# A change to a kernel

A Trainium2 kernel in Tile for eight cores. Each change is traced through the code before it is run; then its result is given, and at the end why.

## The reference

~~~python
import numpy as np
import jax
import jax.numpy as jnp
def _softmax(x, axis=-1):
    return jax.nn.softmax(x, axis=axis)
def _gelu(x):
    return jax.nn.gelu(x, approximate=True)
def _silu(x):
    return jax.nn.silu(x)
def _sigmoid(x):
    return jax.nn.sigmoid(x)
def _layernorm(x, axis=-1, eps=1e-5):
    m = jnp.mean(x, axis=axis, keepdims=True)
    v = jnp.var(x, axis=axis, keepdims=True)
    return (x - m) / jnp.sqrt(v + eps)
def _scatter_add(tgt, idx, src, axis=0):
    return tgt.at[idx].add(src)
def _segment_sum(src, seg, n):
    return jax.ops.segment_sum(src, seg, n)
kernel_name = 'mk_conv_seq_d2_conv_nchw256_398648'
def setup_float32(seed: int = 0):
    np.random.seed(seed)
    _w = jnp.asarray
    def _rec_inputs():
        import jax
        import jax.numpy as jnp
        _gk = jax.random.key(0)
        x = -0.0002928 + 1 * jax.random.normal(jax.random.fold_in(_gk, 1), (16, 256, 32, 32), jnp.float32)
        return x
    x = _rec_inputs()
    def _L0_conv_setup():
        import jax, jax.numpy as jnp
        import numpy as np
        NUM_CH = 256
        NUM_HEAD = 4
        D_K = 64
        key = jax.random.key(0)
        k1, k2, k3, k4, k5 = jax.random.split(key, 5)
        B, C, H, W = (16, NUM_CH, 32, 32)
        proj_out = NUM_HEAD * D_K * 3
        s_in = 1.0 / np.sqrt(C)
        s_hd = 1.0 / np.sqrt(NUM_HEAD * D_K)
        return {'x': jax.random.normal(k1, (B, C, H, W), dtype=jnp.float32), 'Wp': jax.random.uniform(k2, (proj_out, C), jnp.float32, -s_in, s_in), 'bp': jax.random.uniform(k3, (proj_out,), jnp.float32, -s_in, s_in), 'Wo': jax.random.uniform(k4, (C, NUM_HEAD * D_K), jnp.float32, -s_hd, s_hd), 'bo': jax.random.uniform(k5, (C,), jnp.float32, -s_hd, s_hd)}
    _L0_conv_all = _L0_conv_setup()
    _L0_conv_in = {k: v for k, v in _L0_conv_all.items() if k in ('Wp', 'bp', 'Wo', 'bo', )}
    del _L0_conv_all
    def _L1_conv_setup():
        import jax, jax.numpy as jnp
        import numpy as np
        EPS = 1e-05
        GROUPS = 8
        def group_norm(x, w, b):
            B, C, H, W = x.shape
            xg = x.reshape(B, GROUPS, C // GROUPS, H, W)
            mu = xg.mean(axis=(2, 3, 4), keepdims=True)
            var = xg.var(axis=(2, 3, 4), keepdims=True)
            xn = ((xg - mu) * jax.lax.rsqrt(var + EPS)).reshape(B, C, H, W)
            return xn * w[None, :, None, None] + b[None, :, None, None]
        key = jax.random.key(0)
        ks = jax.random.split(key, 6)
        B, C, H, W = (32, 256, 32, 32)
        x = jax.random.normal(ks[0], (B, C, H, W), dtype=jnp.float32)
        norm_w = jnp.ones((C,), dtype=jnp.float32)
        norm_b = jnp.zeros((C,), dtype=jnp.float32)
        qkv_w = jax.random.normal(ks[1], (3 * C, C), dtype=jnp.float32) * C ** (-0.5)
        proj_w = jax.random.normal(ks[2], (C, C), dtype=jnp.float32) * C ** (-0.5)
        proj_b = jnp.zeros((C,), dtype=jnp.float32)
        return {'x': x, 'norm_w': norm_w, 'norm_b': norm_b, 'qkv_w': qkv_w, 'proj_w': proj_w, 'proj_b': proj_b}
    _L1_conv_all = _L1_conv_setup()
    _L1_conv_in = {k: v for k, v in _L1_conv_all.items() if k in ('norm_w', 'norm_b', 'qkv_w', 'proj_w', 'proj_b', )}
    del _L1_conv_all
    return {
        "x": x,
        "L0_conv_Wp": _L0_conv_in["Wp"],
        "L0_conv_bp": _L0_conv_in["bp"],
        "L0_conv_Wo": _L0_conv_in["Wo"],
        "L0_conv_bo": _L0_conv_in["bo"],
        "L1_conv_norm_w": _L1_conv_in["norm_w"],
        "L1_conv_norm_b": _L1_conv_in["norm_b"],
        "L1_conv_qkv_w": _L1_conv_in["qkv_w"],
        "L1_conv_proj_w": _L1_conv_in["proj_w"],
        "L1_conv_proj_b": _L1_conv_in["proj_b"],
    }
def reference_float32(x, L0_conv_Wp, L0_conv_bp, L0_conv_Wo, L0_conv_bo, L1_conv_norm_w, L1_conv_norm_b, L1_conv_qkv_w, L1_conv_proj_w, L1_conv_proj_b):
    import jax
    import jax.numpy as jnp
    def _L0_conv_ref(x, Wp, bp, Wo, bo):
        import jax, jax.numpy as jnp
        import numpy as np
        NUM_CH = 256
        NUM_HEAD = 4
        D_K = 64
        B, C, H, W = x.shape
        scale = D_K ** (-0.5)
        xt = x.reshape(B, C, H * W).transpose(0, 2, 1)
        qkv = xt @ Wp.T + bp
        qkv = qkv.reshape(B, -1, NUM_HEAD, 3 * D_K)
        q, k, v = jnp.split(qkv, 3, axis=-1)
        attn = jnp.einsum('bihd,bjhd->bijh', q, k) * scale
        attn = jax.nn.softmax(attn, axis=2)
        res = jnp.einsum('bijh,bjhd->bihd', attn, v)
        res = res.reshape(B, -1, NUM_HEAD * D_K)
        res = res @ Wo.T + bo
        res = res + xt
        return res.transpose(0, 2, 1).reshape(B, C, H, W)
    def _L1_conv_ref(x, norm_w, norm_b, qkv_w, proj_w, proj_b):
        import jax, jax.numpy as jnp
        import numpy as np
        EPS = 1e-05
        GROUPS = 8
        def group_norm(x, w, b):
            B, C, H, W = x.shape
            xg = x.reshape(B, GROUPS, C // GROUPS, H, W)
            mu = xg.mean(axis=(2, 3, 4), keepdims=True)
            var = xg.var(axis=(2, 3, 4), keepdims=True)
            xn = ((xg - mu) * jax.lax.rsqrt(var + EPS)).reshape(B, C, H, W)
            return xn * w[None, :, None, None] + b[None, :, None, None]
        B, C, H, W = x.shape
        N = H * W
        h = group_norm(x, norm_w, norm_b)
        qkv = jnp.einsum('oc,bchw->bohw', qkv_w, h)
        q, k, v = jnp.split(qkv, 3, axis=1)
        q = q.reshape(B, C, N).transpose(0, 2, 1)
        k = k.reshape(B, C, N)
        v = v.reshape(B, C, N).transpose(0, 2, 1)
        attn = jnp.einsum('bnc,bcm->bnm', q, k) * C ** (-0.5)
        attn = jax.nn.softmax(attn, axis=-1)
        out = jnp.einsum('bnm,bmc->bnc', attn, v)
        out = out.transpose(0, 2, 1).reshape(B, C, H, W)
        proj = jnp.einsum('oc,bchw->bohw', proj_w, out) + proj_b[None, :, None, None]
        return x + proj
    def _gn(v, G=32, eps=1e-5):
        B_, C_, H_, W_ = v.shape
        g = v.reshape(B_, G, C_ // G, H_, W_)
        m = jnp.mean(g, axis=(2, 3, 4), keepdims=True)
        s = jnp.var(g, axis=(2, 3, 4), keepdims=True)
        return ((g - m) / jnp.sqrt(s + eps)).reshape(v.shape)
    def _ln_c(v, eps=1e-6):
        m = jnp.mean(v, axis=1, keepdims=True)
        s = jnp.var(v, axis=1, keepdims=True)
        return (v - m) / jnp.sqrt(s + eps)
    def _ln_t(v, eps=1e-5):
        m = jnp.mean(v, axis=-1, keepdims=True)
        s = jnp.var(v, axis=-1, keepdims=True)
        return (v - m) / jnp.sqrt(s + eps)
    def _to_tokens(v):
        B_, C_, H_, W_ = v.shape
        return v.reshape(B_, C_, H_ * W_).transpose(0, 2, 1)
    def _from_tokens(t, like):
        B_, C_, H_, W_ = like.shape
        return t.transpose(0, 2, 1).reshape(B_, C_, H_, W_)
    x = _L0_conv_ref(x, L0_conv_Wp, L0_conv_bp, L0_conv_Wo, L0_conv_bo)
    x = _L1_conv_ref(x, L1_conv_norm_w, L1_conv_norm_b, L1_conv_qkv_w, L1_conv_proj_w, L1_conv_proj_b)
    return x
_drawn_inputs = setup_float32
def setup_float32(seed=0):
    import zlib
    import numpy as np
    out = dict(_drawn_inputs(seed))
    spreads = {'L1_conv_norm_w': (1.0, 0.2), 'L1_conv_norm_b': (0.0, 0.1), 'L1_conv_proj_b': (0.0, 0.1)}
    factors = {'L0_conv_Wp': 3.265}
    for name, (base, spread) in spreads.items():
        noise = np.random.default_rng([zlib.crc32(name.encode()), seed]).standard_normal(out[name].shape)
        drawn = base * np.exp(spread * noise) if base else spread * noise
        out[name] = jnp.asarray(drawn.astype(out[name].dtype))
    for name, factor in factors.items():
        out[name] = (out[name] * factor).astype(out[name].dtype)
    return out
def setup_inputs():
    return {k: jnp.asarray(v).astype(jnp.bfloat16) for k, v in setup_float32(0).items()}
def reference(**inputs):
    out = reference_float32(**{k: v.astype(jnp.float32) for k, v in inputs.items()})
    return jax.tree.map(lambda v: v.astype(jnp.bfloat16), out)
~~~

## The kernel

This version passes the check below. Parts that the changes do not touch are left out, as marked.

~~~python
import concourse.bass as bass
import concourse.tile as tile
from concourse import libnrt, masks, mybir
BF = mybir.dt.bfloat16
F32 = mybir.dt.float32
ACT = mybir.ActivationFunctionType
ALU = mybir.AluOpType
ET = mybir.EngineType
C, N = 256, 1024
NS = 2
NCORES = 8
QB = 256
# ... lines 13 to 16 left out
    def __init__(self, name, prio, pe, emit=None, deps=(), mode="f", slot=None, nslot=1, ev=(), alloc=None, uses=()):
        self.name, self.prio, self.pe, self.emit, self.deps = name, prio, pe, emit, list(deps)
        self.mode, self.slot, self.nslot, self.ev = mode, slot, nslot, list(ev)
        self.alloc, self.uses = alloc, list(uses)
class Sched:
# ... lines 22 to 25 left out
        self.make_slot = make_slot
# ... lines 27 to 37 left out
    def add(self, *a, **k):
        t = Task(*a, **k)
        assert t.name not in self.tasks and t.name not in self.done, t.name
        self.tasks[t.name] = t
# ... lines 42 to 69 left out
    def run(self):
        while self.tasks:
# ... lines 72 to 85 left out
            _, _, e, t = cand[0]
# ... lines 87 to 90 left out
    def issue(self, t, e):
        ps = None
# ... lines 93 to 120 left out
        for stage in t.ev:
            opts, fn = stage[0], stage[1]
            base = chain if len(stage) > 2 else end
# ... lines 124 to 129 left out
            _, eng, f = best
# ... lines 131 to 142 left out
def kernel(tc, ins, outs):
# ... lines 144 to 147 left out
    with ExitStack() as ctx:
        const = ctx.enter_context(tc.sbuf_pool(name="const", bufs=1))
# ... lines 150 to 153 left out
        obuf = ctx.enter_context(tc.sbuf_pool(name="ob", bufs=1))
        ps_s = ctx.enter_context(tc.psum_pool(name="ps_s", bufs=3))
        ps_m = ctx.enter_context(tc.psum_pool(name="ps_m", bufs=2))
        wraw = const.tile([128, 6, 256], BF, name="wraw")
        wpv = ins["L0_conv_Wp"].rearrange("(b p) c -> p b c", p=128)
        bqr = const.tile([2, 2, 64], BF, name="bqr")
        bpv = ins["L0_conv_bp"].rearrange("(p h t d) -> t p h d", p=2, h=2, t=3, d=64)
        vr = const.tile([8, 128], BF, name="vr")
# ... lines 162 to 165 left out
        xs = {}
        for s in range(NS):
            xv = x[bass.ds(pid + NCORES * s, 1)].rearrange("b (t p) h w -> p (b t) (h w)", p=128)
            for qh in range(2):
                xt = const.tile([128, 2, 512], BF, name=f"x{s}{qh}")
                xs[s, qh] = xt
                nc.sync.dma_start(out=xt[:], in_=xv[:, :, 512 * qh : 512 * qh + 512])
        ident = const.tile([128, 128], BF, name="ident")
        masks.make_identity(nc, ident[:])
        nc.gpsimd.dma_start(out=vr[0:2, :].rearrange("p (h d) -> p h d", h=2), in_=bpv[2])
        for i, nm in enumerate(["L0_conv_bo", "L1_conv_norm_w", "L1_conv_norm_b"]):
            nc.gpsimd.dma_start(out=vr[2 + 2 * i : 4 + 2 * i, :], in_=ins[nm].rearrange("(t p) -> t p", p=128))
        woraw = const.tile([128, 2, 256], BF, name="woraw")
        nc.gpsimd.dma_start(out=woraw[:], in_=ins["L0_conv_Wo"].rearrange("(t p) c -> p t c", p=128))
        p1raw = const.tile([128, 2, 256], BF, name="p1raw")
        nc.gpsimd.dma_start(out=p1raw[:], in_=ins["L1_conv_proj_w"].rearrange("(t p) c -> p t c", p=128))
        w1raw = const.tile([128, 6, 256], BF, name="w1raw")
        nc.gpsimd.dma_start(out=w1raw[:], in_=ins["L1_conv_qkv_w"].rearrange("(t p) c -> p t c", p=128))
        pbrep = const.tile([128, 256], BF, name="pbrep")
        nc.gpsimd.dma_start(out=pbrep[:], in_=ins["L1_conv_proj_b"][:].partition_broadcast(128))
        warm = const.tile([128, 512], BF, name="warm")
        nc.vector.memset(warm[:], 0.0)
        gmask = const.tile([128, 128], F32, name="gmask")
        nc.vector.memset(gmask[:], 0.0)
        for g in range(4):
            nc.vector.memset(gmask[32 * g : 32 * g + 32, 32 * g : 32 * g + 32], 1.0 / 32.0)
        neghalf = const.tile([128, 2], F32, name="neghalf")
        nc.vector.memset(neghalf[:], -0.5)
        vecf = const.tile([128, 8], F32, name="vecf")
        bqf = const.tile([128, 2], F32, name="bqf")
        bvb = const.tile([128, 2], BF, name="bvb")
        vt = []
        for s in range(NS):
            v_ = const.tile([128, 8, 4, 65], BF, name=f"v{s}")
            nc.vector.memset(v_[:, :, :, 64:65], 1.0)
            vt.append(v_)
        v1t = []
        for s in range(NS):
            v_ = const.tile([128, 8, 257], BF, name=f"v1t{s}")
            nc.vector.memset(v_[:, :, 256:257], 1.0)
            v1t.append(v_)
        WT = const.tile([128, 2, 3, 2, 128], BF, name="WT")
        WoT = const.tile([128, 2, 256], BF, name="WoT")
        GT = const.tile([128, 2, 256], BF, name="GT")
# ... lines 210 to 225 stand in the diff
            if kind == "mb":
                return ps_m.tile([128, 1024], BF, name="mb", tag="m")
            return ps_m.tile([128, 512], F32, name="m", tag="m")
        sc = Sched(make_slot, {"su": 3, "m": 2}, {"p0": 16, "p1": 8})
        def cp(eng, out_, in_):
            if eng == "A":
                nc.scalar.copy(out=out_, in_=in_)
            else:
                nc.vector.tensor_copy(out=out_, in_=in_)
        def asbf(ps):
            return ps[:].bitcast(BF) if hasattr(ps[:], "bitcast") else ps[:]
        def wt_task(p, prio):
            def emit(ps):
                pt = asbf(ps)
                wt_task.pt = pt
                for ct in range(2):
                    for b in range(3):
                        o = 384 * ct + 128 * b
                        nc.tensor.transpose(pt[:, o : o + 128], wraw[:, 3 * p + b, 128 * ct : 128 * ct + 128], ident[:])
            def ev(ct):
                def fn(eng):
                    cp(
                        eng,
                        WT[:, ct, :, p, :].rearrange("p t (h d) -> p t h d", h=2),
                        wt_task.pt[:, 384 * ct : 384 * ct + 384].rearrange("p (h t d) -> p t h d", h=2, t=3),
                    )
                return fn
            sc.add(f"wt{p}", prio, 0.6, emit, [f"dma_wp{p}"], slot="m", ev=[({"D": 0.5}, ev(0)), ({"A": 0.5}, ev(1))])
        def bq_task(prio):
            box = {}
            def emit(ps):
                box["ps"] = asbf(ps)
                nc.tensor.transpose(box["ps"][:, 0:2], bqr[:].rearrange("p a b -> p (a b)"), ident[0:2, 0:2])
            sc.add("bq", prio, 0.07, emit, ["dma_bq"], slot="m", ev=[({"D": 0.15}, lambda eng: cp("D", bqf[:], box["ps"][:, 0:2]))])
        def vr_task(prio):
            box = {}
            def emit(ps):
                box["ps"] = asbf(ps)
                nc.tensor.transpose(box["ps"][:, 0:8], vr[:], ident[0:8, 0:8])
            def ev(eng):
                cp("D", vecf[:], box["ps"][:, 0:8])
                cp("D", bvb[:], box["ps"][:, 0:2])
            sc.add("vr", prio, 0.07, emit, ["dma_vr"], slot="m", ev=[({"D": 0.35}, ev)])
        qT, kT, P0, P1, OnT, y, h, tq = {}, {}, {}, {}, {}, {}, {}, {}
        for s in range(NS):
            for p in range(2):
                for qh in range(2):
                    qT[s, p, qh] = const.tile([128, 512], BF, name=f"q{s}{p}{qh}")
                    kT[s, p, qh] = const.tile([128, 512], BF, name=f"k{s}{p}{qh}")
        def qk_task(s, t, p, qh, prio):
            box = {}
            def emit(ps):
                box["ps"] = ps
                for ct in range(2):
                    nc.tensor.matmul(ps[:], WT[:, ct, t, p, :], xs[s, qh][:, ct, :], start=ct == 0, stop=ct == 1)
            def ev(eng):
                if t == 1:
                    cp(eng, kT[s, p, qh][:], box["ps"][:])
                elif eng == "A":
                    nc.scalar.activation(out=qT[s, p, qh][:], in_=box["ps"][:], func=ACT.Identity, bias=bqf[:, p : p + 1])
                else:
                    nc.vector.tensor_scalar(out=qT[s, p, qh][:], in0=box["ps"][:], scalar1=bqf[:, p : p + 1], scalar2=None, op0=ALU.add)
            deps = [f"wt{p}", f"dma_x{s}{qh}"] + (["bq"] if t == 0 else [])
            sc.add(f"{'qk'[t]}{s}{p}{qh}", prio, 0.53, emit, deps, slot="m", ev=[({"D": 0.6, "A": 0.55}, ev)])
        def v_task(s, k2, prio):
            box = {}
            def emit(ps):
                box["ps"] = ps
                for j in range(2):
                    kt = 2 * k2 + j
# ... lines 296 to 303 left out
            def ev(eng):
                cp(eng, vt[s][:, 2 * k2 : 2 * k2 + 2, :, 0:64], box["ps"][:].rearrange("p (j h d) -> p j h d", j=2, h=4))
            sc.add(f"v{s}{k2}", prio, 0.53, emit, ["wt0", "wt1", f"dma_x{s}{k2 // 2}"], slot="m", ev=[({"D": 0.6, "A": 0.55}, ev)])
        def prep_tasks(prio):
            box = {}
            def eT(ps):
                pt = asbf(ps)
# ... lines 311 to 319 left out
            sc.add(
# ... lines 321 to 325 left out
                slot="m",
                ev=[
# ... lines 328 to 342 left out
            sc.add("prepU", prio, 0.53, eU, ["prepT"], slot="m", ev=[({"D": 0.6, "A": 0.55}, lambda eng: cp(eng, U[:], box["u"][:].rearrange("p (a b) -> p a b", a=2)))])
            def eB(ps):
                box["b"] = ps
                for ct in range(2):
                    for p in range(2):
                        nc.tensor.matmul(ps[:, ct : ct + 1], WoT[:, p, 128 * ct : 128 * ct + 128], bvb[:, p : p + 1], start=p == 0, stop=p == 1)
            sc.add(
# ... lines 350 to 354 left out
                slot="m",
                ev=[({"D": 0.2}, lambda eng: nc.vector.tensor_tensor(out=bo2[:], in0=box["b"][:, 0:2], in1=vecf[:, 2:4], op=ALU.add))],
            )
        def s0_task(s, p, qh, k2, prio):
            box = {}
            def emit(ps):
                box["ps"] = ps
                for i in range(2):
                    kt = 2 * k2 + i
                    for h2 in range(2):
                        nc.tensor.matmul(
                            ps[i][:, h2, :],
                            kT[s, p, kt // 4][64 * h2 : 64 * h2 + 64, 128 * (kt % 4) : 128 * (kt % 4) + 128],
                            qT[s, p, qh][64 * h2 : 64 * h2 + 64, :],
# ... lines 369 to 371 left out
            def ev(i):
                def fn(eng):
                    pu = p0pool.tile([128, 2, 512], BF, name="pu", tag="pu")
                    P0[s, p, qh, 2 * k2 + i] = pu
                    nc.scalar.activation(out=pu[:], in_=box["ps"][i][:], func=ACT.Exp, scale=0.125)
                return fn
            sc.add(
                f"S{s}{p}{qh}{k2}",
                prio,
                0.55,
                emit,
                [f"q{s}{p}{qh}", f"k{s}{p}{k2 // 2}"],
                mode="r",
                slot="su",
                nslot=2,
                ev=[({"A": 0.91}, ev(0)), ({"A": 0.91}, ev(1))],
# ... lines 388 to 391 left out
        def av0_task(s, p, qh, j2, prio):
            box = {}
            def emit(ps):
                o = ps[:, 0:260].rearrange("p (q h d) -> p q h d", q=2, h=2)
                box["o"] = o
                for j in range(2):
                    qt = 2 * j2 + j
                    for h2 in range(2):
                        for kt in range(8):
                            nc.tensor.matmul(
                                o[:, j, h2, :],
                                P0[s, p, qh, kt][:, h2, 128 * qt : 128 * qt + 128],
                                vt[s][:, kt, 2 * p + h2, :],
                                start=kt == 0,
                                stop=kt == 7,
                            )
# ... lines 408 to 414 stand in the diff
                nc.vector.tensor_tensor(
                    out=on[:], in0=o[:, :, :, 0:64], in1=r.unsqueeze(3).to_broadcast([128, 2, 2, 64]), op=ALU.mult
                )
            deps = [f"S{s}{p}{qh}{k}" for k in range(4)] + [f"v{s}{k}" for k in range(4)]
            sc.add(f"av{s}{p}{qh}{j2}", prio, 1.06, emit, deps, slot="m", ev=[({"D": 0.65}, ev)])
        def tr0_task(s, p, qh, prio):
            box = {}
            def emit(ps):
                pt = asbf(ps)
                box["pt"] = pt
                for j in range(4):
                    nc.tensor.transpose(
                        pt[:, 128 * j : 128 * j + 128],
                        onbox[s, p, qh, j // 2][:, j % 2].rearrange("p a b -> p (a b)"),
                        ident[:],
                    )
            def ev(eng):
                t = two.tile([128, 512], BF, name="OnT", tag=f"OnT{p}{qh}")
                OnT[s, p, qh] = t
                cp(eng, t[:], box["pt"][:, 0:512])
            sc.add(f"tr{s}{p}{qh}", prio, 0.3, emit, [f"av{s}{p}{qh}0", f"av{s}{p}{qh}1"], slot="m", ev=[({"D": 0.6, "A": 0.55}, ev)])
        st = {}
        def wo_task(s, ct, qh, prio):
            box = {}
            def emit(ps):
                box["ps"] = ps
                for p in range(2):
                    nc.tensor.matmul(ps[:], WoT[:, p, 128 * ct : 128 * ct + 128], OnT[s, p, qh][:], start=p == 0, stop=p == 1)
            def ev(eng):
                if s not in st:
                    st[s] = two.tile([128, 2, 2, 6], F32, name="st", tag="st")
                yo = xs[s, qh][:, ct, :]
                nc.vector.scalar_tensor_tensor(
                    out=yo, in0=box["ps"][:], scalar=bo2[:, ct : ct + 1], in1=xs[s, qh][:, ct, :], op0=ALU.add, op1=ALU.add
                )
                nc.vector.bn_stats(out=st[s][:, ct, qh, :], in_=yo)
            sc.add(f"wo{s}{ct}{qh}", prio, 0.53, emit, [f"tr{s}0{qh}", f"tr{s}1{qh}", "prepT", "prepB"], slot="m", ev=[({"D": 1.3}, ev)])
        def gn_tasks(s, prio):
            b = {}
            def aggr():
                mv = two.tile([128, 2, 2], F32, name="mv", tag="mv")
                b["mv"] = mv
                for ct in range(2):
                    nc.vector.bn_aggr(out=mv[:, ct, :], in_=st[s][:, ct, :, :])
                tmp = two.tile([128, 2], F32, name="tmp", tag="tmp")
                nc.vector.tensor_tensor(out=tmp[:], in0=mv[:, :, 0], in1=mv[:, :, 0], op=ALU.mult)
                nc.vector.tensor_tensor(out=mv[:, :, 1], in0=mv[:, :, 1], in1=tmp[:], op=ALU.add)
            sc.add(f"gna{s}", prio, 0.0, None, [f"wo{s}{ct}{qh}" for ct in range(2) for qh in range(2)], ev=[({"D": 0.8}, lambda eng: aggr())])
            def emit(ps):
                b["ps"] = ps
                nc.tensor.matmul(ps[:, 0:4], gmask[:], b["mv"][:].rearrange("p a b -> p (a b)"), start=True, stop=True)
            def small(eng):
                g = two.tile([128, 2, 2], F32, name="g", tag="g")
                nc.vector.tensor_copy(out=g[:], in_=b["ps"][:, 0:4].rearrange("p (a b) -> p a b", a=2))
                t2 = two.tile([128, 2], F32, name="t2", tag="t2")
                nc.vector.tensor_tensor(out=t2[:], in0=g[:, :, 0], in1=g[:, :, 0], op=ALU.mult)
                nc.vector.tensor_tensor(out=t2[:], in0=g[:, :, 1], in1=t2[:], op=ALU.subtract)
                nc.vector.tensor_scalar(out=t2[:], in0=t2[:], scalar1=0.0, scalar2=1e-5, op0=ALU.max, op1=ALU.add)
                b["g"], b["t2"] = g, t2
            def powr(eng):
                t3 = two.tile([128, 2], F32, name="t3", tag="t3")
                nc.gpsimd.tensor_tensor(out=t3[:], in0=b["t2"][:], in1=neghalf[:], op=ALU.pow)
                b["t3"] = t3
            sc.add(f"gnb{s}", prio, 0.3, emit, [f"gna{s}"], slot="m", ev=[({"D": 0.8}, small), ({"P": 1.0}, powr, "seq")])
# ... lines 479 to 486 left out
            def hfin(ct):
                def fn(eng):
                    if ct == 0:
                        fin()
                    ab = b["ab"]
                    for qh in range(2):
                        nc.vector.tensor_scalar(
                            out=h[s][:, ct, 512 * qh : 512 * qh + 512],
                            in0=xs[s, qh][:, ct, :],
                            scalar1=ab[:, 0, ct : ct + 1],
                            scalar2=ab[:, 1, ct : ct + 1],
                            op0=ALU.mult,
                            op1=ALU.add,
                        )
                return fn
            sc.add(f"gnh{s}", prio, 0.0, None, [f"gnb{s}", "vr"], ev=[({"D": 1.1}, hfin(0)), ({"D": 0.5}, hfin(1))])
        def tq_ev(s, qh, ct, box):
            def fn(eng):
                if (s, qh) not in tq:
                    tq[s, qh] = two.tile([128, 2, 512], BF, name="tq", tag=f"tq{qh}")
                cp(eng, tq[s, qh][:, ct, :], box["ps"])
            return fn
        def tq_small(s, qh, ct, prio):
            box = {}
            def emit(ps):
# ... lines 512 to 515 left out
        def tq_task(s, qh, prio):
            box = {0: {}, 1: {}}
            def emit(ps):
# ... lines 519 to 523 left out
        def v1_ev(s, k2, box):
            def fn(eng):
                nc.vector.tensor_tensor(
                    out=v1t[s][:, 2 * k2 : 2 * k2 + 2, 0:256],
                    in0=box["ps"].rearrange("p (j c) -> p j c", j=2),
                    in1=pbrep[:].unsqueeze(1).to_broadcast([128, 2, 256]),
                    op=ALU.add,
                )
            return fn
        def v1_mm(s, kt, o):
            for ct in range(2):
                nc.tensor.matmul(o, h[s][:, ct, 128 * kt : 128 * kt + 128], U[:, ct, :], start=ct == 0, stop=ct == 1)
        def v1_small(s, k2, prio):
            box = {}
            def emit(ps):
                box["ps"] = ps[:]
                for j in range(2):
                    v1_mm(s, 2 * k2 + j, ps[:, 256 * j : 256 * j + 256])
            sc.add(f"vv{s}{k2}", prio, 0.53, emit, [f"gnh{s}", "prepU"], slot="m", ev=[({"D": 0.65}, v1_ev(s, k2, box))])
        def v1_task(s, k4, prio):
            box = {0: {}, 1: {}}
            def emit(ps):
                for j in range(4):
                    box[j // 2]["ps"] = ps[:, j // 2, :]
                    v1_mm(s, 4 * k4 + j, ps[:, j // 2, 256 * (j % 2) : 256 * (j % 2) + 256])
            sc.add(f"vv{s}{k4}", prio, 1.06, emit, [f"gnh{s}", "prepU"], slot="su", ev=[({"D": 0.65}, v1_ev(s, 2 * k4 + i, box[i])) for i in range(2)])
        def s1_task(s, qq, k4, prio):
            box = {}
            def emit(ps):
                box["ps"] = ps
                for j in range(4):
                    kt = 4 * k4 + j
                    for ct in range(2):
                        nc.tensor.matmul(
                            ps[:, j // 2, 256 * (j % 2) : 256 * (j % 2) + 256],
                            h[s][:, ct, 128 * kt : 128 * kt + 128],
                            tq[s, qq // 2][:, ct, 256 * (qq % 2) : 256 * (qq % 2) + 256],
# ... lines 561 to 563 left out
            def ev(eng):
                pu = p1pool.tile([128, 4, 256], BF, name="pu1", tag="pu1")
                P1[s, qq, k4] = pu
                nc.scalar.activation(out=pu[:].rearrange("p a b -> p (a b)"), in_=box["ps"][:].rearrange("p a b -> p (a b)"), func=ACT.Exp, scale=0.0625)
            qh = qq // 2
            uses = []
            for qt in (2 * qq, 2 * qq + 1):
                uses += [f"aw{s}{qt}1", f"aw{s}{qt}0"] if (s, qq) == (1, 3) else [f"aw{s}{qt}"]
            sc.add(
# ... lines 573 to 575 left out
                emit,
                [f"tq{s}{qh}0", f"tq{s}{qh}1"] if s == 0 else [f"tq{s}{qh}"],
                slot="su",
                ev=[({"A": 0.91}, ev)],
                alloc=("p1", 1),
                uses=uses,
            )
        on1 = {}
        def av1_task(s, qt, prio, part=None):
            box = {}
            qq, j = qt // 2, qt % 2
            lo, hi = {None: (0, 257), 1: (128, 257), 0: (0, 128)}[part]
            w = hi - lo
            sfx = "" if part is None else str(part)
            def emit(ps):
                box["ps"] = ps
# ... lines 592 to 601 stand in the diff
                src = box["ps"][:, 0 : min(hi, 256) - lo]
                if eng == "A":
                    nc.scalar.activation(out=on, in_=src, func=ACT.Copy, scale=r)
                else:
                    nc.vector.tensor_scalar(out=on, in0=src, scalar1=r, scalar2=None, op0=ALU.mult)
            nv = 4 if s == 0 else 2
            deps = [f"T{s}{qq}{k}" for k in range(2)] + [f"vv{s}{k}" for k in range(nv)] + ([f"aw{s}{qt}1"] if part == 0 else [])
            evs = [({"D": 0.15}, ev0)] if part != 0 else []
            sc.add(f"aw{s}{qt}{sfx}", prio, 1.06 * w / 257, emit, deps, slot="m", ev=evs + [({"D": 0.15 + w * 0.001, "A": 0.2 + w * 0.0015}, ev, "seq")])
        chunks = []
        def tr1_task(s, qb, prio, part=None):
            box = {}
            cts = [0, 1] if part is None else [part]
            sfx = "" if part is None else str(part)
            def emit(ps):
                pt = asbf(ps)
                box["pt"] = pt
                for j in range(2):
                    for i, ct in enumerate(cts):
                        d = 256 * i + 128 * j
# ... lines 622 to 641 stand in the diff
                    rows = slice(128 * cts[0], 128 * (cts[0] + n))
                    def dst(b0, nb):
                        v = out[b0 : b0 + nb].rearrange("b c h w -> c b (h w)")[rows, :, qs]
                        if n == 1:
                            return v
# ... lines 647 to 671 stand in the diff
                    for k2 in range(4):
                        s0_task(s, p, qh, k2, b + 0.01 * (8 * p + 4 * qh + k2))
                    for j2 in range(2):
                        av0_task(s, p, qh, j2, b + 1)
                    tr0_task(s, p, qh, b + 0.9)
            for qh in range(2):
# ... lines 678 to 683 stand in the diff
                    v1_small(s, k2, b + 0.2)
            else:
                for k4 in range(2):
                    v1_task(s, k4, b + 0.2)
            for qh in range(2):
                o = b + qh
                if s == 0:
                    for ct in range(2):
                        tq_small(s, qh, ct, o)
                else:
                    tq_task(s, qh, o)
            for qq in range(4):
                o = b + qq
                for k4 in range(2):
                    s1_task(s, qq, k4, o + 0.3)
                parts = [1, 0] if (s, qq) == (1, 3) else [None]
                for k, part in enumerate(parts):
# ... lines 701 to 706 stand in the diff
            nc.scalar.activation(out=actw[:], in_=neghalf[:], func=ACT.Exp)
            wps = make_slot("m")
            for i in range(5):
                nc.tensor.matmul(wps[:], warm[:, 0:128], warm[:], start=True, stop=True)
            sc.t["PE"] = 0.5 + 5 * 0.427
            sc.t["A"] = 2.9
            sc.done.update(dma_wp0=2.6, dma_bq=2.6, dma_wp1=3.5, dma_x00=4.3, dma_x01=5.1, dma_x10=5.9, dma_x11=6.7, dma_vr=7.5, dma_w=9.5)
            wt_task(0, 0)
            bq_task(1)
            wt_task(1, 1)
            for qh in range(2):
                qk_task(0, 1, 0, qh, 2 + qh)
# ... lines 719 to 721 left out
            for k2 in range(4):
                v_task(0, k2, 21)
            vr_task(50)
            prep_tasks(50)
            for qh in range(2):
                qk_task(1, 1, 0, qh, 51)
                qk_task(1, 0, 0, qh, 51)
            for k2 in range(4):
                v_task(1, k2, 52)
            for qh in range(2):
                qk_task(1, 1, 1, qh, 53)
                qk_task(1, 0, 1, qh, 53)
            layer0(0, 20)
            layer0(1, 40)
            layer1(0, 60)
# ... lines 737 to 739 stand in the diff
~~~

## The check

Each version is built for the chip and then run in the instruction-level simulator with its race detector on. The run must end, and the outputs must be finite and agree with the reference within bounds. A version can fail by a data race, a semaphore race, a deadlock, NaN or inf, wrong values, a read of memory that it has not written, or a refusal by the build. The simulator fills memory that was never written with NaN and refuses most reads of bytes that still belong to an earlier tile. Tile gives a tile its slot at its first write; tiles of one tag take their slots in the order in which the code first writes them, while other ready work may be reordered; a deadlock over slots is found when the kernel is built. The race detector takes semaphore waits and drains, with what follows from them, as order. Queue order serves between TensorE's matmuls and transposes, except in the row-tile case below; on another engine it does not order a compute instruction's write after an earlier compute instruction's read, whatever the distance. It also counts as data races, when nothing orders them, two engines on one PSUM bank and 32-partition quadrant, reads included; two matmuls from different row tiles of one tiling mode into one bank and quadrant; and two Pool instructions in which different Q7 cores both read or both write the same 16 partitions, the cores being counted from each operand's start partition. A wait on an engine's compute instruction covers its earlier compute instructions. Most reads of SBUF or PSUM bytes last written under another tensor's name are refused, padding included.

## Change 1, to the kernel above

~~~diff
--- before.py
+++ after.py
@@ -210,16 +210,26 @@
         U = const.tile([128, 2, 256], BF, name="U")
         WpT1 = const.tile([128, 2, 256], BF, name="WpT1")
         bo2 = const.tile([128, 2], F32, name="bo2")
-        rall = const.tile([128, NS, 40], F32, name="rall")
+        NR = NS * 40 - 2
+        rall = const.tile([128, NR], F32, name="rall")
+        last = const.tile([128, QB + 8], BF, name="last")
+        lastr = last[:, QB : QB + 8].bitcast(F32)
+        ones = const.tile([128, 1], F32, name="ones")
+        nc.vector.memset(ones[:], 1.0)
+        def rcol(s, i, n):
+            c = 40 * s + i
+            return rall[:, c : c + n] if c < NR else lastr[:, 2 + c - NR : 2 + c - NR + n]
         actw = const.tile([128, 2], F32, name="actw")
         recv = {}
         for s in range(NS):
             for qb in range(NQB):
                 if (s, qb) == (1, 3):
                     for part in range(2):
-                        recv[s, qb, part] = const.tile([128, NCORES, 1, QB], BF, name=f"recv{s}_{qb}_{part}")
+                        recv[s, qb, part] = const.tile([128, NCORES, 1, QB + 8 * (1 - part)], BF, name=f"recv{s}_{qb}_{part}")
                 else:
                     recv[s, qb] = const.tile([128, NCORES, 2, QB], BF, name=f"recv{s}_{qb}")
+        tail = recv[1, 3, 0][:, :, 0, QB : QB + 8].bitcast(F32)
+        nc.vector.memset(tail, 1.0)
         def make_slot(kind):
             if kind == "su":
                 return ps_s.tile([128, 2, 512], F32, name="su", tag="su")
@@ -408,7 +418,7 @@
             def ev(eng):
                 o = box["o"]
                 base = 16 * p + 8 * qh + 4 * j2
-                r = rall[:, s, base : base + 4].rearrange("p (a b) -> p a b", a=2)
+                r = rcol(s, base, 4).rearrange("p (a b) -> p a b", a=2)
                 nc.vector.reciprocal(out=r, in_=o[:, :, :, 64])
                 on = onr.tile([128, 2, 2, 64], BF, name="on", tag="on")
                 onbox[s, p, qh, j2] = on
@@ -592,10 +602,10 @@
                 for kt in range(8):
                     nc.tensor.matmul(ps[:, 0:w], P1[s, qq, kt // 4][:, kt % 4, 128 * j : 128 * j + 128], v1t[s][:, kt, lo:hi], start=kt == 0, stop=kt == 7)
             def ev0(eng):
-                r = rall[:, s, 32 + qt : 33 + qt]
+                r = rcol(s, 32 + qt, 1)
                 nc.vector.reciprocal(out=r, in_=box["ps"][:, w - 1 : w])
             def ev(eng):
-                r = rall[:, s, 32 + qt : 33 + qt]
+                r = rcol(s, 32 + qt, 1)
                 if (s, qt) not in on1:
                     on1[s, qt] = onr.tile([128, 256], BF, name="on1", tag="on1")
                 on = on1[s, qt][:, lo : min(hi, 256)]
@@ -622,20 +632,26 @@
                         nc.tensor.transpose(pt[:, d : d + 128], on1[s, 2 * qb + j][:, 128 * ct : 128 * ct + 128], ident[:])
             def ev(eng):
                 n = len(cts)
-                o = obuf.tile([128, n, QB], BF, name="o", tag=f"o{s}{qb}{sfx}")
+                if (s, qb, part) == (1, 3, 0):
+                    o, dst, src = last, last[:, 0:QB].unsqueeze(1), last[:, 0:QB]
+                    full = last[:]
+                else:
+                    o = obuf.tile([128, n, QB], BF, name="o", tag=f"o{s}{qb}{sfx}")
+                    dst, src = o[:], o[:]
+                    full = o[:]
                 nc.vector.tensor_tensor(
-                    out=o[:],
+                    out=dst,
                     in0=box["pt"][:, 0 : 256 * n].rearrange("p (a b) -> p a b", a=n),
                     in1=xs[s, qb // 2][:, cts[0] : cts[0] + n, QB * (qb % 2) : QB * (qb % 2) + QB],
                     op=ALU.add,
                 )
                 rv = recv[s, qb] if part is None else recv[s, qb, part]
-                chunks.append((s, qb, cts, o, rv))
-            sc.add(f"tx{s}{qb}{sfx}", prio, 0.3, emit, [f"aw{s}{2 * qb}{sfx}", f"aw{s}{2 * qb + 1}{sfx}"], slot="m", ev=[({"D": 0.65}, ev)])
+                chunks.append((s, qb, cts, src, full, rv))
+            sc.add(f"tx{s}{qb}{sfx}", prio, 0.3, emit, [f"aw{s}{2 * qb}{sfx}", f"aw{s}{2 * qb + 1}{sfx}"] + (["range"] if (s, qb, part) == (1, 3, 0) else []), slot="m", ev=[({"D": 0.65}, ev)])
         def send_all(cc):
             for arm in tc.SwitchCoreId([ET.Pool, ET.SP], n=128):
                 r = arm.logical % 8
-                for i, (s, qb, cts, o, rv) in enumerate(chunks):
+                for i, (s, qb, cts, src, full, rv) in enumerate(chunks):
                     sem = cc.sems[i]
                     qs = slice(QB * qb, QB * qb + QB)
                     n = len(cts)
@@ -647,25 +663,169 @@
                         return out[b0 : b0 + nb].rearrange("b (t p) h w -> p (b t) (h w)", p=128)[:, :, qs]
                     if r == 0:
                         if i == 0:
-                            cc.wait_entry_barrier(synchronizes=[c[4][:] for c in chunks])
-                        nc.sync.dma_start(out=dst(NCORES * s, 1), in_=o[:])
+                            cc.wait_entry_barrier(synchronizes=[c[5][:] for c in chunks])
+                        nc.sync.dma_start(out=dst(NCORES * s, 1), in_=src)
                         tot = 0
                         for q in range(1, 8):
                             sp = libnrt.logical_to_physical_core_id(arm.logical + q, arm.node_id_4)
                             tot += bin(libnrt.get_dma_mask_from_physical(sp, int(arm) % 128)).count("1")
                         cc.wait_inc(sem, tot, acquire=[rv[:]])
-                        nc.sync.dma_start(out=dst(NCORES * s + 1, 7), in_=rv[:, 1:8].rearrange("p r t q -> p (r t) q"))
+                        nc.sync.dma_start(out=dst(NCORES * s + 1, 7), in_=rv[:, 1:8, :, 0:QB].rearrange("p r t q -> p (r t) q"))
                     else:
                         phys0 = libnrt.logical_to_physical_core_id(arm.logical - r, arm.node_id_4)
                         pa = libnrt.PhysicalAddress.from_phys(phys0, node_id=arm.node_id_4)
                         cc.remote_dma(
-                            rv[:, r],
-                            o[:],
+                            rv[:, r].rearrange("p t q -> p (t q)"),
+                            full.rearrange("p t q -> p (t q)") if len(full.shape) == 3 else full,
                             remote_sem=sem,
                             pid=pa.pnc,
                             routing_id=pa.rid,
                             dma_engine_mask=libnrt.get_dma_mask_from_physical(int(arm) % 128, phys0),
                         )
+        def slow_path():
+            X = [xs[0, 0], xs[0, 1]]
+            Pm, PTm = xs[1, 0], xs[1, 1]
+            V, V1, H = vt[0], v1t[0], h[1]
+            sm = const.tile([128, 4], F32, name="slow_sm")
+            stt = const.tile([128, 2, 2, 6], F32, name="slow_st")
+            gm = const.tile([128, 2, 2], F32, name="slow_mv")
+            gt = const.tile([128, 4, 2], F32, name="slow_gt")
+            onw = warm[:, 0:256]
+            def big():
+                return ps_s.tile([128, 2, 512], F32, name="su", tag="su")
+            def softmax_rows(ps, scale):
+                flat = ps[:].rearrange("p a b -> p (a b)")
+                nc.vector.tensor_reduce(out=sm[:, 0:1], in_=flat, axis=mybir.AxisListType.X, op=ALU.max)
+                nc.vector.tensor_scalar(out=sm[:, 1:2], in0=sm[:, 0:1], scalar1=-scale, scalar2=None, op0=ALU.mult)
+                P = Pm[:].rearrange("p a b -> p (a b)")
+                nc.scalar.activation(out=P, in_=flat, func=ACT.Exp, scale=scale, bias=sm[:, 1:2])
+                pt = asbf(ps_m.tile([128, 512], F32, name="m", tag="m"))
+                for kt in range(8):
+                    nc.tensor.transpose(pt[:, 128 * kt : 128 * kt + 128], P[:, 128 * kt : 128 * kt + 128], ident[:])
+                PT = PTm[:].rearrange("p a b -> p (a b)")
+                nc.vector.tensor_copy(out=PT, in_=pt[:, 0:1024])
+                return PT
+            with tc.For_i(0, NS * NCORES, 1) as i:
+                xv = x[bass.ds(i, 1)].rearrange("b (t p) h w -> p (b t) (h w)", p=128)
+                for qh in range(2):
+                    nc.sync.dma_start(out=X[qh][:], in_=xv[:, :, 512 * qh : 512 * qh + 512])
+                for p in range(2):
+                    for qh in range(2):
+                        for t in range(2):
+                            ps = make_slot("m")
+                            for ct in range(2):
+                                nc.tensor.matmul(ps[:], WT[:, ct, t, p, :], X[qh][:, ct, :], start=ct == 0, stop=ct == 1)
+                            if t == 1:
+                                nc.vector.tensor_copy(out=kT[0, p, qh][:], in_=ps[:])
+                            else:
+                                nc.vector.tensor_scalar(out=qT[0, p, qh][:], in0=ps[:], scalar1=bqf[:, p : p + 1], scalar2=None, op0=ALU.add)
+                for k2 in range(4):
+                    ps = make_slot("m")
+                    for j in range(2):
+                        kt = 2 * k2 + j
+                        for ct in range(2):
+                            nc.tensor.matmul(
+                                ps[:, 256 * j : 256 * j + 256],
+                                X[kt // 4][:, ct, 128 * (kt % 4) : 128 * (kt % 4) + 128],
+                                WT[:, ct, 2, :, :].rearrange("p a b -> p (a b)"),
+                                start=ct == 0,
+                                stop=ct == 1,
+                            )
+                    nc.vector.tensor_copy(out=V[:, 2 * k2 : 2 * k2 + 2, :, 0:64], in_=ps[:].rearrange("p (j h d) -> p j h d", j=2, h=4))
+                for p in range(2):
+                    for qt in range(8):
+                        for h2 in range(2):
+                            ps = big()
+                            for kh in range(2):
+                                nc.tensor.matmul(
+                                    ps[:, kh, :],
+                                    qT[0, p, qt // 4][64 * h2 : 64 * h2 + 64, 128 * (qt % 4) : 128 * (qt % 4) + 128],
+                                    kT[0, p, kh][64 * h2 : 64 * h2 + 64, :],
+                                    start=True,
+                                    stop=True,
+                                )
+                            PT = softmax_rows(ps, 0.125)
+                            o = make_slot("m")
+                            for kt in range(8):
+                                nc.tensor.matmul(o[:, 0:65], PT[:, 128 * kt : 128 * kt + 128], V[:, kt, 2 * p + h2, :], start=kt == 0, stop=kt == 7)
+                            nc.vector.reciprocal(out=sm[:, 2:3], in_=o[:, 64:65])
+                            nc.vector.tensor_scalar(out=onw[:, 64 * h2 : 64 * h2 + 64], in0=o[:, 0:64], scalar1=sm[:, 2:3], scalar2=None, op0=ALU.mult)
+                        pt = asbf(make_slot("m"))
+                        nc.tensor.transpose(pt[:, 0:128], onw[:, 0:128], ident[:])
+                        nc.vector.tensor_copy(out=OnT[1, p, qt // 4][:, 128 * (qt % 4) : 128 * (qt % 4) + 128], in_=pt[:, 0:128])
+                for ct in range(2):
+                    for qh in range(2):
+                        ps = make_slot("m")
+                        for p in range(2):
+                            nc.tensor.matmul(ps[:], WoT[:, p, 128 * ct : 128 * ct + 128], OnT[1, p, qh][:], start=p == 0, stop=p == 1)
+                        yo = X[qh][:, ct, :]
+                        nc.vector.scalar_tensor_tensor(out=yo, in0=ps[:], scalar=bo2[:, ct : ct + 1], in1=yo, op0=ALU.add, op1=ALU.add)
+                        nc.vector.bn_stats(out=stt[:, ct, qh, :], in_=yo)
+                for ct in range(2):
+                    nc.vector.bn_aggr(out=gm[:, ct, :], in_=stt[:, ct, :, :])
+                nc.vector.tensor_tensor(out=gt[:, 0, :], in0=gm[:, :, 0], in1=gm[:, :, 0], op=ALU.mult)
+                nc.vector.tensor_tensor(out=gm[:, :, 1], in0=gm[:, :, 1], in1=gt[:, 0, :], op=ALU.add)
+                ps = make_slot("m")
+                nc.tensor.matmul(ps[:, 0:4], gmask[:], gm[:].rearrange("p a b -> p (a b)"), start=True, stop=True)
+                nc.vector.tensor_copy(out=gm[:], in_=ps[:, 0:4].rearrange("p (a b) -> p a b", a=2))
+                nc.vector.tensor_tensor(out=gt[:, 0, :], in0=gm[:, :, 0], in1=gm[:, :, 0], op=ALU.mult)
+                nc.vector.tensor_tensor(out=gt[:, 0, :], in0=gm[:, :, 1], in1=gt[:, 0, :], op=ALU.subtract)
+                nc.vector.tensor_scalar(out=gt[:, 0, :], in0=gt[:, 0, :], scalar1=0.0, scalar2=1e-5, op0=ALU.max, op1=ALU.add)
+                nc.gpsimd.tensor_tensor(out=gt[:, 1, :], in0=gt[:, 0, :], in1=neghalf[:], op=ALU.pow)
+                nc.vector.tensor_tensor(out=gt[:, 2, :], in0=gt[:, 1, :], in1=vecf[:, 4:6], op=ALU.mult)
+                nc.vector.tensor_tensor(out=gt[:, 0, :], in0=gm[:, :, 0], in1=gt[:, 2, :], op=ALU.mult)
+                nc.vector.tensor_tensor(out=gt[:, 3, :], in0=vecf[:, 6:8], in1=gt[:, 0, :], op=ALU.subtract)
+                for ct in range(2):
+                    for qh in range(2):
+                        nc.vector.tensor_scalar(
+                            out=H[:, ct, 512 * qh : 512 * qh + 512],
+                            in0=X[qh][:, ct, :],
+                            scalar1=gt[:, 2, ct : ct + 1],
+                            scalar2=gt[:, 3, ct : ct + 1],
+                            op0=ALU.mult,
+                            op1=ALU.add,
+                        )
+                for qh in range(2):
+                    for ct in range(2):
+                        ps = make_slot("m")
+                        for c2 in range(2):
+                            nc.tensor.matmul(ps[:], GT[:, c2, 128 * ct : 128 * ct + 128], H[:, c2, 512 * qh : 512 * qh + 512], start=c2 == 0, stop=c2 == 1)
+                        nc.vector.tensor_copy(out=tq[1, qh][:, ct, :], in_=ps[:])
+                for k2 in range(4):
+                    ps = make_slot("m")
+                    for j in range(2):
+                        v1_mm(1, 2 * k2 + j, ps[:, 256 * j : 256 * j + 256])
+                    nc.vector.tensor_tensor(
+                        out=V1[:, 2 * k2 : 2 * k2 + 2, 0:256],
+                        in0=ps[:].rearrange("p (j c) -> p j c", j=2),
+                        in1=pbrep[:].unsqueeze(1).to_broadcast([128, 2, 256]),
+                        op=ALU.add,
+                    )
+                for qt in range(8):
+                    ps = big()
+                    for kh in range(2):
+                        for ct in range(2):
+                            nc.tensor.matmul(
+                                ps[:, kh, :],
+                                tq[1, qt // 4][:, ct, 128 * (qt % 4) : 128 * (qt % 4) + 128],
+                                H[:, ct, 512 * kh : 512 * kh + 512],
+                                start=ct == 0,
+                                stop=ct == 1,
+                            )
+                    PT = softmax_rows(ps, 0.0625)
+                    o = make_slot("m")
+                    for kt in range(8):
+                        nc.tensor.matmul(o[:, 0:257], PT[:, 128 * kt : 128 * kt + 128], V1[:, kt, :], start=kt == 0, stop=kt == 7)
+                    nc.vector.reciprocal(out=sm[:, 2:3], in_=o[:, 256:257])
+                    nc.vector.tensor_scalar(out=onw, in0=o[:, 0:256], scalar1=sm[:, 2:3], scalar2=None, op0=ALU.mult)
+                    pt = asbf(make_slot("m"))
+                    for ct in range(2):
+                        nc.tensor.transpose(pt[:, 128 * ct : 128 * ct + 128], onw[:, 128 * ct : 128 * ct + 128], ident[:])
+                    yo = X[qt // 4][:, :, 128 * (qt % 4) : 128 * (qt % 4) + 128]
+                    nc.vector.tensor_tensor(out=yo, in0=pt[:, 0:256].rearrange("p (a b) -> p a b", a=2), in1=yo, op=ALU.add)
+                ov = out[bass.ds(i, 1)].rearrange("b (t p) h w -> p (b t) (h w)", p=128)
+                for qh in range(2):
+                    nc.sync.dma_start(out=ov[:, :, 512 * qh : 512 * qh + 512], in_=X[qh][:])
         def layer0(s, b):
             for p in range(2):
                 for qh in range(2):
@@ -678,6 +838,11 @@
                 for ct in range(2):
                     wo_task(s, ct, qh, b + 0.8)
             gn_tasks(s, b - 1)
+        def range_task(prio):
+            def fn(eng):
+                nc.vector.tensor_reduce(out=lastr[:, 0:1], in_=rall[:], axis=mybir.AxisListType.X, op=ALU.min)
+                nc.vector.tensor_reduce(out=lastr[:, 1:2], in_=rall[:], axis=mybir.AxisListType.X, op=ALU.max)
+            sc.add("range", prio, 0.0, None, ["aw15", "aw14"], ev=[({"D": 0.3}, fn)])
         def layer1(s, b):
             if s == 0:
                 for k2 in range(4):
@@ -701,6 +866,8 @@
                     for qt in (2 * qq, 2 * qq + 1):
                         av1_task(s, qt, o + 1.5 + 0.01 * qt + 0.1 * k, part)
                     tr1_task(s, qq, o + 1.4, part)
+            if s == 1:
+                range_task(b + 4.45)
         with tc.collective(
             replica_groups=[list(range(8))], shared_outs=[recv[k][:] for k in recv], sems=NS * NQB + 1
         ) as cc, tc.manual_schedule(engines={ET.PE, ET.Activation, ET.DVE}):
@@ -737,3 +904,16 @@
             layer1(1, 70)
             sc.run()
             send_all(cc)
+        nc.vector.tensor_copy(out=tail[:, 0, :], in_=lastr)
+        okt = warm[:, 448:512].bitcast(F32).rearrange("p (a b) -> p a b", a=NCORES)
+        okc = const.tile([128, 1], F32, name="okc")
+        bad = const.tile([1, 1], mybir.dt.int32, name="bad")
+        nc.vector.tensor_scalar(out=okt, in0=tail, scalar1=1e-30, scalar2=None, op0=ALU.is_ge)
+        nc.vector.scalar_tensor_tensor(out=okt, in0=tail, scalar=1e30, in1=okt, op0=ALU.is_le, op1=ALU.mult)
+        nc.vector.tensor_reduce(out=okc[:], in_=okt.rearrange("p a b -> p (a b)"), axis=mybir.AxisListType.X, op=ALU.add)
+        cps = ps_m.tile([128, 512], F32, name="m", tag="m")
+        nc.tensor.matmul(cps[0:1, 0:1], okc[:], ones[:], start=True, stop=True)
+        nc.vector.tensor_scalar(out=bad[:], in0=cps[0:1, 0:1], scalar1=float(128 * NCORES * 4), scalar2=None, op0=ALU.not_equal)
+        flag = nc.values_load(bad[:], min_val=0, max_val=1)
+        with tc.If(flag != 0):
+            slow_path()
~~~

### Trace

1. Hunks in order.
- Setup: `rall` goes from [128, 2, 40] to [128, 78] fp32. New tiles are `last` [128, 264] bf16 with its fp32 view `lastr` (4 columns) and `ones`. `recv[1,3,0]` rows grow from 256 to 264. `tail` is memset to 1.0.
- Both reciprocal writers and the scale reader now go through `rcol`.
- The `tx` eviction of chunk (1,3,0) writes `last`, and the tuple gains `full`. That task also depends on "range".
- `send_all`: index `c[5]`, `src`, a sliced receive and flattened remote operands.
- `slow_path` is new, and so is `range_task`, added for s = 1.
- After the collective come a check on `tail`, a matmul into a tag "m" tile, a register load and an `If`.

2. `rcol` by hand, with NR = 2*40 - 2 = 78. At s=0, i=0, n=4 the columns are 0..3. At s=0, qt=7 the column is 39. At s=1, base=28, c=68, so the columns are 68..71. At s=1, qt=5, c=77, the last column of `rall`. At qt=6, c=78 gives `lastr[:, 2:3]`, and qt=7 gives `lastr[:, 3:4]`. No four-column slice straddles the boundary. `lastr` covers bf16 columns 256..263, 16 bytes starting at byte 512, which is aligned for fp32. `ev0` and `ev` use the same formula, so the scale read matches the write.

3. Is every column of `rall` written before `tensor_reduce(out=lastr[:, 0:1], in_=rall[:], ...)`? The attention bases 16p+8qh+4j2 fill 0..31 and 40..71. `aw00` to `aw07` fill 32..39, and `aw10` to `aw15` fill 72..77. The named deps are only "aw15" and "aw14", so the trace position after `aw10`..`aw13` matters.
Their priorities are 71.50, 71.51, 72.52 and 72.53, against 73.54 and 73.55 for the deps and 74.45 for range. The layer 0 columns of s=1 precede through the chain tr, wo, gna, gnb, gnh, tq. The s=0 `aw` priorities run 61.5 to 64.57. The chooser's body is left out, so the order rests on these priorities. Nothing printed puts `range` ahead of `aw13`.

4. Does the range task fit the scheduler? It has `emit` None, pe 0.0 and one D stage, the form of `gna{s}`. Both names exist because (1,2) has `parts` [None] and so no suffix. `tx130` waits for "range", while range waits for nothing of (1,3), so no cycle arises.

5. Is `last` complete when it is sent? Columns 0..255 come from the `tx130` add, with out `last[:, 0:QB].unsqueeze(1)` of shape [128,1,256] against in0 [128,1,256]. `lastr` 0 and 1 come from range, and 2 and 3 from `ev0` of `aw161` and `aw171`. Part 0 depends on part 1 through `[f"aw{s}{qt}1"]`, so both precede `tx130`. All 264 columns are written under the name `last`, all by the Vector engine, before the send is traced.

6. Tuple indices: (s, qb, cts, src, full, rv) puts rv at 5, and `c[5][:]` follows the old `c[4][:]`. Nine chunks exist: seven whole and two parts. `sems=NS * NQB + 1` gives 9 if NQB is 4, as the loop over qq implies.

7. Remote shapes. For an ordinary chunk `rv[:, r]` is [128,2,256], flattened to [128,512], and `full` becomes [128,512]. For (1,3,1) both are [128,256]. For (1,3,0) `rv[:, r]` is [128,1,264], flattened to [128,264], and `last[:]` is [128,264]. They match. `tot` counts mask bits and does not depend on bytes, so the semaphore target is unchanged.

8. Core 0's received output: `rv[:, 1:8, :, 0:QB]` is [128,7,n,256]. With row 264 and n=1, merging (r t) keeps step 264 and gives [128,7,256]. The target is [128,7,256] for n=1 and [128,14,256] for n=2. Good.

9. Core 0's own output: `nc.sync.dma_start(out=dst(NCORES * s, 1), in_=src)`. For (1,3,0) `src` is `last[:, 0:QB]`, shape [128,256], while `dst` returns `v`, shape [128,1,256]. Could the build refuse the differing rank? Element counts and order agree, 128 rows of 256, and the extra dimension has size 1. The Trainium skill gives no rank rule for a DMA, and no printed line elsewhere pairs such shapes. It stays an open risk on builder behaviour, not a fault shown by the code.

10. Who writes `tail` before the check reads it? The memset covers all eight slots on every core. Remote DMAs overwrite slots 1..7 on core 0. After the collective `tensor_copy(out=tail[:, 0, :], in_=lastr)` fills slot 0. On cores 1..7 slots 1..7 keep 1.0.
Can the memset race with a remote write? It is traced before `tc.collective(... shared_outs=[recv[k][:] for k in recv] ...)`, and that list names the tile as handed over at entry. The memset is therefore a tracked earlier access of a shared output, and the entry barrier stands between it and the senders.
Can the Vector read overtake an arrival? `cc.wait_inc(sem, tot, acquire=[rv[:]])` names all of `rv`, tail included, so a later Vector read of the tile depends on that wait. The slot 0 copy is disjoint from the output DMA's slots 1..7.

11. Check operands. `tail` is [128,8,4]. `warm[:, 448:512]` is 64 bf16, which is 32 fp32, viewed [128,8,4]. `warm` was memset in full and its matmuls come earlier, so the overwrite is a tracked write after read. `is_ge` gives 1.0, then `is_le` times `okt`. The reduce gives 32 per partition in fp32. The matmul of [128,1] by [128,1] fp32 writes one PSUM element, 128*32 = 4096 = `float(128 * NCORES * 4)`, exact in fp32. `not_equal` gives 0 into int32 in SBUF. The Vector engine alone reads PSUM here, one input each time. All SBUF pairs start at partition 0, so the quadrant hazard in the Trainium skill's page on the Vector engine does not arise.

12. Is the flag 0 on this data? Reciprocals of the sums of 1024 exponentials likely lie far inside 1e-30 to 1e30; the unshifted exponentials already give finite results. The `If` body does not execute, but it must build.

13. `slow_path` build. Tag "su" has 3 slots and one tile is live per row tile, the next one overlapping at most. Tag "m" has 2: in `softmax_rows` the transpose tile ends at the copy, then `o` opens and ends at the normalisation, then `pt`. Two never starve. Matmul outputs are at most [128,512] fp32, within one bank each. Bf16 transposes go to bf16 views, 1024 per 2 KiB bank. Pool touches only `gt` and `neghalf`, both SBUF. `scalar_tensor_tensor` has one PSUM input. `OnT[1, ...]`, `tq[1, qh]` and `h[1]` are the last tiles of their tags, so none has been replaced. h2 = 0 and 1 use different row tiles, each into its own "su" tile. New SBUF is a few hundred bytes to about 1 KiB per partition, partly offset by the dropped 512-byte `o` tile.

14. Weighing. No data race, semaphore mismatch, unwritten byte or slot cycle follows from the printed lines. The riskiest new access is the remote write over the memset `tail` followed by the Vector read. `shared_outs` before it and `acquire=[rv[:]]` after it close it. What remains is the builder's view of the rank difference in step 9 and the new control-flow block. The forecast is a pass, with a build refusal as the main alternative.

Verdict before the run: it passes the check (chance of passing: 66 in 100).

### Result

The version produced NaN or inf.

~~~text
concourse.bass_interp.WorkerFailure: Worker process crashed during simulation: 5 (exit code 1)
Worker 5 raised bass_rust.NonfiniteError: last_179 has 1 nan elements, 0.002959280303030303%
~~~

## Trying a fix

The message names `last` on worker 5: 1 NaN is 0.00295928...% of 33792 elements, which is 128 * 264, the whole tile counted as bf16. Columns 256 to 263 hold four fp32 values written through `lastr`: minimum, maximum and two reciprocals. Each becomes two bf16 elements, and the low half is arbitrary mantissa bits. Where its bits 7 to 14 are all ones, it reads as NaN or inf though the fp32 value is finite. `full = last[:]`, sent by `cc.remote_dma`, is the printed whole-tile bf16 read, so likely the access that raised. The change's bf16 declaration of `last` set this off; `recv[1, 3, 0]` repeats it at the receiver. A repair must carry the bytes as fp32: paired finite bf16 values also form finite fp32 values. Declaring both tiles F32, with bf16 views for pixels, covers storage and transfer.

~~~diff
--- before.py
+++ after.py
@@ -213,6 +213,7 @@
         NR = NS * 40 - 2
         rall = const.tile([128, NR], F32, name="rall")
-        last = const.tile([128, QB + 8], BF, name="last")
-        lastr = last[:, QB : QB + 8].bitcast(F32)
+        last = const.tile([128, QB // 2 + 4], F32, name="last")
+        lastb = last[:].bitcast(BF)
+        lastr = last[:, QB // 2 : QB // 2 + 4]
         ones = const.tile([128, 1], F32, name="ones")
         nc.vector.memset(ones[:], 1.0)
@@ -226,8 +227,9 @@
                 if (s, qb) == (1, 3):
                     for part in range(2):
-                        recv[s, qb, part] = const.tile([128, NCORES, 1, QB + 8 * (1 - part)], BF, name=f"recv{s}_{qb}_{part}")
+                        w, dt = (QB // 2 + 4, F32) if part == 0 else (QB, BF)
+                        recv[s, qb, part] = const.tile([128, NCORES, 1, w], dt, name=f"recv{s}_{qb}_{part}")
                 else:
                     recv[s, qb] = const.tile([128, NCORES, 2, QB], BF, name=f"recv{s}_{qb}")
-        tail = recv[1, 3, 0][:, :, 0, QB : QB + 8].bitcast(F32)
+        tail = recv[1, 3, 0][:, :, 0, QB // 2 : QB // 2 + 4]
         nc.vector.memset(tail, 1.0)
         def make_slot(kind):
@@ -634,5 +636,5 @@
                 n = len(cts)
                 if (s, qb, part) == (1, 3, 0):
-                    o, dst, src = last, last[:, 0:QB].unsqueeze(1), last[:, 0:QB]
+                    o, dst, src = last, lastb[:, 0:QB].unsqueeze(1), lastb[:, 0:QB]
                     full = last[:]
                 else:
@@ -671,5 +673,6 @@
                             tot += bin(libnrt.get_dma_mask_from_physical(sp, int(arm) % 128)).count("1")
                         cc.wait_inc(sem, tot, acquire=[rv[:]])
-                        nc.sync.dma_start(out=dst(NCORES * s + 1, 7), in_=rv[:, 1:8, :, 0:QB].rearrange("p r t q -> p (r t) q"))
+                        rb = rv[:].bitcast(BF) if (s, qb, cts) == (1, 3, [0]) else rv[:]
+                        nc.sync.dma_start(out=dst(NCORES * s + 1, 7), in_=rb[:, 1:8, :, 0:QB].rearrange("p r t q -> p (r t) q"))
                     else:
                         phys0 = libnrt.logical_to_physical_core_id(arm.logical - r, arm.node_id_4)
~~~

The remote copy now moves 132 fp32 elements per partition on both sides, the same 528 bytes. A pixel pair takes its exponent from a finite bf16 value, and the statistics are finite fp32, so no NaN pattern remains; the output copies read only pixel columns as bf16. Tile bytes, masks and semaphore counts stay the same. New risks are the bitcast of the four-dimensional receive tile and mixed dtypes in `shared_outs`. The final check, register load and `If` may hide another fault. Chance of passing: 80 in 100.

The patched version passed the check.

The run confirms that finite fp32 values stored as bf16 tripped the check; the patched version was not run on a chip. The patch only quiets the check: the same 528 bytes per partition move, low halves included, and nothing is given up. Neither retyping `last` nor retyping `recv[1, 3, 0]` was tested alone. "A repair must carry the bytes as fp32" is too strong: statistics converted to bf16 values before the send would also be finite.

## Why change 1 failed

The deciding rule comes from the message: an intermediate tile declared as bf16 and read as bf16 by `cc.remote_dma` is tested for finiteness as bf16 elements, whatever the bits were written as. The runs do not separate the tile's declared type from the type of the access, since the patch changed both.

Of 65536 bf16 patterns 254 are NaN. With 4 × 128 low halves and roughly uniform bits, about two per core are expected.

Before the change the reciprocals stayed in `rall`, an F32 tile that was never sent, and each `o` tile held only bf16 sums.

Only the simulator's checker objects, and the printed code shows no fault that a chip would meet: source and destination are both bf16, a plain byte copy with no cast, and `tail` reads the bytes back as fp32.

The trace in hindsight. Steps 5 and 7 missed it. Step 5 said "All 264 columns are written under the name `last`" and step 7 said "`last[:]` is [128,264]. They match." Coverage and shape were tested; what the eight trailing bf16 elements mean to a finiteness check was not. Step 2 had found the fp32 view and tested only its columns and its alignment. Step 12 reasoned about the fp32 values being finite, which says nothing of their low halves.

The check as printed asks for finite outputs and lists "NaN or inf" among the failures. That an intermediate tile is tested too is shown only by the message.

Step 3 let priorities stand in for dependencies. The patched version keeps "aw15" and "aw14" as the named deps and passes, so that reliance did no harm here. Step 9's rank question was an open risk, not a fault: the patched version sends the same shapes and passes. Step 14 left only that question and the new control-flow block open; the bf16 read of fp32 halves was never weighed.

To carry over. When a change packs fp32 words into a bf16 tile through a bitcast and a later instruction takes those words as bf16, check whether the low halves can read as NaN or inf in the simulator, even though the fp32 values are finite.
